# A change to a kernel

A Trainium2 kernel in raw Bass. Each change is traced through the code before it is run; then its result is given, and at the end why.

## The inputs

From the reference program:

~~~python
kernel_name = 'mk_gps_d1_gnn_r32_c95ee0'
~~~

The reference program's inputs, by name, type and shape:

~~~text
x: float32 [625, 256]
src: int32 [20000]
dst: int32 [20000]
L0_gnn_Wq: float32 [256, 256]
L0_gnn_bq: float32 [256]
L0_gnn_Wk: float32 [256, 256]
L0_gnn_bk: float32 [256]
L0_gnn_Wv: float32 [256, 256]
L0_gnn_bv: float32 [256]
L0_gnn_Wskip: float32 [256, 256]
L0_gnn_bskip: float32 [256]
L0_gnn_gamma: float32 [256]
L0_gnn_beta_ln: float32 [256]
L0_mix_w_qkv: float32 [1536, 256]
L0_mix_w_out: float32 [256, 512]
L0_mix_b_out: float32 [256]
L0_ffn_ln1_w: float32 [256]
L0_ffn_ln2_w: float32 [256]
L0_ffn_wq: float32 [256, 256]
L0_ffn_wk: float32 [128, 256]
L0_ffn_wv: float32 [128, 256]
L0_ffn_wo: float32 [256, 256]
L0_ffn_router_w: float32 [8, 256]
L0_ffn_w1: float32 [8, 682, 256]
L0_ffn_w2: float32 [8, 256, 682]
L0_ffn_w3: float32 [8, 682, 256]
~~~

## The kernel

This version passes the check below. Parts that the changes do not touch are left out, as marked.

~~~python
import numpy as np
import concourse.bass as bass
from concourse import mybir
from contextlib import ExitStack
fp32 = mybir.dt.float32
bf16 = mybir.dt.bfloat16
fp16 = mybir.dt.float16
i32 = mybir.dt.int32
u32 = mybir.dt.uint32
ALU = mybir.AluOpType
ACT = mybir.ActivationFunctionType
AX = mybir.AxisListType
N, D = 625, 256
NT, TP = 5, 125
KC = D // 128
# ... lines 16 to 23 stand in the diff
HH = HID // 2
# ... lines 25 to 28 left out
EPS = 1e-5
EPS_RMS = 1e-6
BIG = 1e30
def build(nc, x, edge_groups, edge_src, edge_dst, w_gnn, b_gnn_qk, b_gnn_vs, w_mix_kv, w_mix_q,
# ... lines 33 to 37 left out
    with ctx:
        def sb(name, shape, dt=fp32):
            return ctx.enter_context(nc.sbuf_tensor(name, shape, dt))
        def sem(name):
            return ctx.enter_context(nc.semaphore(name))
        W13 = sb("W13", [128, NE, KC, 2 * HID])
        W2 = sb("W2", [128, NE, 2 * HC, D])
        w2_flat = W2[:, :, :, :].rearrange("p e k d -> p (e k d)")
        kvc = w2_flat[:, 0:5120].rearrange("p (i n) -> p i n", i=NT)
        wgnn = w2_flat[:, 5120:7168].rearrange("p (k n) -> p k n", k=KC)
        wkv = w2_flat[:, 7168:9216].rearrange("p (k n) -> p k n", k=KC)
        wmq = w2_flat[:, 9216:10240].rearrange("p (e n) -> p e n", e=4)
        wmo = w2_flat[:, 10240:11264].rearrange("p (e n) -> p e n", e=4)
        M1 = w2_flat[:, 11264:12288].rearrange("p (e n) -> p e n", e=4)
        NLATE = 5
        late_flat = W13[:, NE - NLATE:NE, :, :].rearrange("p e k n -> p (e k n)")
        VS = late_flat[0:TP, 0:2560].rearrange("p (i n) -> p i n", i=NT)
        gqkT = late_flat[:, 2560:5060].rearrange("p (m n) -> p m n", m=4)
# ... lines 56 to 62 stand in the diff
        zrow = late_flat[:, 12565:12821]
        rowv = late_flat[0:TP, 12821:13589].rearrange("p (k n) -> p k n", k=3)
        gamma, beta, bout = (rowv[:, k, :] for k in range(3))
        CM = sb("CM", [128, 4352])
        AT = CM[0:TP, 0:1250].rearrange("p (u j n) -> p u j n", u=2, j=NT)
# ... lines 68 to 71 left out
        zero16 = CM[:, 3926:4182].bitcast(fp16)
        xblk = CM[:, 0:512].rearrange("p (u n) -> p u n", u=2)
        xTb = CM[:, 512:1024].rearrange("p (u k n) -> p u k n", u=2, k=KC)
        gb = CM[:, 1024:1024 + 4 * HH].rearrange("p (u j n) -> p u j n", u=2, j=2)
# ... lines 76 to 93 stand in the diff
        dsti = ER[0:TP, 1120:1280].bitcast(i32)
        srci = ER[0:TP, 1280:1440].bitcast(i32)
        iota16 = ER[0:TP, 1440:1756].bitcast(fp16)[:, 0:N]
        xnT = sb("xnT", [128, KC, N])
        xn = sb("xn", [TP, NT, D])
        x1 = sb("x1", [TP, NT, D])
        hrow = sb("hrow", [TP, NT, D])
# ... lines 101 to 107 left out
        ident = cf[:, 0:128]
# ... lines 109 to 114 left out
        causal = cbf[0:TP, 384:384 + TP]
# ... lines 116 to 123 stand in the diff
        rkv = sb("rkv", [TP, NT, 8])
        gmm = sb("gmm", [NG, 2])
        crow = sb("crow", [1, 512])
        rr = sb("rr", [1, 920])
# ... lines 128 to 130 left out
        rd = sb("rd", [TP, 4])
        mn2 = sb("mn2", [TP, 20])
        den2 = sb("den2", [TP, 20])
        rt = sb("rt", [TP, 864])
        rti = sb("rti", [TP, 64], u32)
        blki = sb("blki", [1, 32], i32)
        ps = ctx.enter_context(nc.psum_tensor("ps", [128, 8, 512], fp32))
        def flat(b, n=1024):
            return ps[:, b:b + (n + 511) // 512, :].rearrange("p b n -> p (b n)")[:, 0:n]
        ld_x, ld_const, ld_edges, ld_gnn, ld_mix, ld_ffn, ld_rows = (
            sem(n) for n in ("ld_x", "ld_const", "ld_edges", "ld_gnn", "ld_mix", "ld_ffn", "ld_rows"))
        ld_w, ld_late, xg_zeroed = sem("ld_w"), sem("ld_late"), sem("xg_zeroed")
        link_dve, link_pool = sem("link_dve"), sem("link_pool")
# ... lines 144 to 164 stand in the diff
        qkv_used = sem("qkv_used")
        S2_ps, max2_done, exp2_done, ET_ps, ET_done, AV2_done, y_done, O2_used = (
            sem(n) for n in ("S2_ps", "max2_done", "exp2_done", "ET_ps", "ET_done", "AV2_done",
                             "y_done", "O2_used"))
        yT_ps, yT_done, wo_ps, x2_done = (sem(n) for n in ("yT_ps", "yT_done", "wo_ps", "x2_done"))
        ms3, r3, flat_done, flatT_ps, flatT_done, logit_ps = (
            sem(n) for n in ("ms3", "r3", "flat_done", "flatT_ps", "flatT_done", "logit_ps"))
        rmax_done, rexp_done, sel_done, rank_ps, blk_done, slot_done, scattered = (
            sem(n) for n in ("rmax_done", "rexp_done", "sel_done", "rank_ps", "blk_done", "slot_done",
                             "scattered"))
        xblk_ld = [sem("xblk_ld0"), sem("xblk_ld1")]
        y_stored, last_y_stored, y_free = sem("y_stored"), sem("last_y_stored"), sem("y_free")
        mxT_ps, mxT_done, ab_ps, silu_done, g_done, gT_ps, gT_copied, y_ps, y_copied = (
            sem(n) for n in ("mxT_ps", "mxT_done", "ab_ps", "silu_done", "g_done", "gT_ps",
# ... lines 179 to 184 stand in the diff
            sp.dma_start(X, x.rearrange("(i p) c -> p i c", p=TP)).then_inc(ld_x, 16)
            sp.dma_start(cf[:, :], c_f32).then_inc(ld_const, 16)
            sp.dma_start(edgesg, edge_groups).then_inc(ld_edges, 16)
            sp.dma_start(crow[:, :], c_row).then_inc(ld_edges, 16)
            sp.dma_start(dsti, edge_dst).then_inc(ld_edges, 16)
            sp.dma_start(srci, edge_src).then_inc(ld_edges, 16)
            sp.dma_start(iota16, c_iota.partition_broadcast(TP)).then_inc(ld_edges, 16)
# ... lines 192 to 194 left out
            sp.dma_start(wkv, w_mix_kv).then_inc(ld_mix, 16)
            sp.dma_start(wmq, w_mix_q).then_inc(ld_mix, 16)
            sp.dma_start(wmo, w_mix_out).then_inc(ld_mix, 16)
# ... lines 198 to 201 left out
            sp.dma_start(wqkv, w_ffn_qkv).then_inc(ld_ffn, 16)
# ... lines 203 to 215 stand in the diff
                    sp.dma_start(W2[:, e, HC * j:HC * j + 2, :],
# ... lines 217 to 220 left out
            sp.wait_ge(var2, 1)
# ... lines 222 to 237 left out
        def _(pool):
            steps = [0]
            def link(ins):
                steps[0] += 1
                ins.then_inc(link_pool, 1)
                pool.wait_ge(link_pool, steps[0])
            nc.gpsimd.memset(powm[:, :], -0.5).then_inc(consts_set, 1)
            nc.gpsimd.memset(zero16, 0.0).then_inc(consts_set, 1)
            nc.gpsimd.memset(zrow, 0.0).then_inc(consts_set, 1)
# ... lines 247 to 271 stand in the diff
                for i in range(NT):
                    nc.gpsimd.indirect_dma_start(
                        xg, bass.IndirectOffsetOnAxis(rti[:, 40 + 5 * k + i:41 + 5 * k + i], 0),
                        hrow[:, i, :], None).then_inc(scattered, 16)
# ... lines 276 to 292 left out
        def _(act):
            for i in range(NT):
                act.wait_ge(xnT_ps, i + 1)
                nc.scalar.copy(xnT[:, :, i * TP:(i + 1) * TP],
                               ps[:, i % 2, 0:256].rearrange("p (k n) -> p k n", k=KC)[:, :, 0:TP]).then_inc(xnT_done, 1)
            act.wait_ge(bq_scaled, 1)
            for j in range(8):
                m, (a, b) = j // 2, HALVES[j % 2]
# ... lines 301 to 324 stand in the diff
                    act.wait_ge(AV_done, n - 1)
                nc.scalar.copy(AT[:, n % 2, :, :],
                               flat(4)[0:TP, 0:640].rearrange("p (j n) -> p j n", j=NT)[:, :, 0:TP]).then_inc(AT_done, 1)
            for n in range(20):
                act.wait_ge(S_used, n + 1)
                nc.scalar.activation(E[:, n % 3, :], E[:, n % 3, :], ACT.Exp,
# ... lines 331 to 336 stand in the diff
            nc.scalar.activation(VS[:, :, D:512], VS[:, :, D:512], ACT.Gelu).then_inc(gelu_done, 1)
# ... lines 338 to 366 left out
            for n in range(20):
# ... lines 368 to 372 left out
                nc.scalar.activation(E[:, n % 3, 0:w], flat(2 * (n % 2))[0:TP, 0:w], ACT.Exp,
                                     bias=mn2[:, n:n + 1], scale=1.0,
                                     accum_out=den2[:, n:n + 1]).then_inc(exp2_done, 1)
# ... lines 376 to 416 left out
        def _(pe):
# ... lines 418 to 423 left out
            for i in range(NT):
                pe.wait_ge(xn_done, i + 1)
# ... lines 426 to 431 stand in the diff
                m, (a, b) = j // 2, HALVES[j % 2]
                if j >= 4:
                    pe.wait_ge(qk_done, j - 3)
                for k in range(KC):
# ... lines 436 to 512 stand in the diff
                pe.wait_ge(A_done, n + 1)
# ... lines 514 to 519 left out
            for n in range(20):
# ... lines 521 to 524 left out
                for a, b in ((0, 512), (512, N)):
                    ins = nc.tensor.matmul(flat(2 * (n % 2))[0:TP, a:b], gqkT[r:r + 64, h // 2, i * TP:(i + 1) * TP],
                                           gqkT[r:r + 64, 2 + h // 2, a:b], start=True, stop=True)
# ... lines 528 to 539 stand in the diff
            gnn_AV(17)
            gnn_T(19)
            gnn_AV(18)
# ... lines 543 to 548 stand in the diff
                    pe.wait_ge(hT_done, i - 1)
                two_transposes(i % 2, hrow[:, i, :]).then_inc(hT_ps, 1)
# ... lines 551 to 603 left out
            for n in range(20):
# ... lines 605 to 612 left out
                for a, b in zip(edges, edges[1:]):
                    b1 = min(b, 512)
                    last = b == w
# ... lines 616 to 721 left out
        def _(dve):
            steps = [0]
            def link(ins):
                steps[0] += 1
                ins.then_inc(link_dve, 1)
                dve.wait_ge(link_dve, steps[0])
            def stats(src):
                for i in range(NT):
                    ins = nc.vector.bn_stats(st[:, i, :], src[:, i, :])
                link(ins)
# ... lines 732 to 738 stand in the diff
            nc.vector.tensor_reduce(gmm[:, 0:1], edgesg, AX.X, ALU.min)
            nc.vector.tensor_reduce(gmm[:, 1:2], edgesg, AX.X, ALU.max).then_inc(gmm_done, 1)
            dve.wait_ge(rstd1, 1)
            for i in range(NT):
                nc.vector.tensor_scalar(xn[:, i, :], X[:, i, :], mv[:, i, 0:1], rstd[:, i:i + 1],
                                        ALU.subtract, ALU.mult).then_inc(xn_done, 1)
            nc.vector.tensor_copy(srcf, srci)
            link(nc.vector.tensor_copy(dstf, dsti))
# ... lines 747 to 768 stand in the diff
            link(nc.vector.tensor_reduce(rr[:, 705:710], r3_, AX.X, ALU.max))
            link(nc.vector.tensor_scalar(rr[:, 710:715], rr[:, 700:705], -1.0, float(NG), ALU.mult, ALU.add))
            link(nc.vector.tensor_scalar(rr[:, 710:715], rr[:, 710:715], float(NG - 1), None, ALU.min))
            link(nc.vector.tensor_scalar(rr[:, 715:720], rr[:, 710:715], 1.0, None, ALU.add))
            link(nc.vector.tensor_tensor(rr[:, 715:720], rr[:, 715:720], rr[:, 705:710], ALU.max))
# ... lines 774 to 822 stand in the diff
                                               scalar=0.0, op0=ALU.mult, op1=ALU.add,
                                               accum_out=den[:, n:n + 1]).then_inc(A_done, 1)
            def gnn_out(i):
                dve.wait_ge(A_done, 4 * i + 4)
# ... lines 827 to 842 stand in the diff
                                               in1=edge_mask[:, i, :], scale=1.0, scalar=3e38, op0=ALU.add, op1=ALU.min,
# ... lines 844 to 855 stand in the diff
                ins = nc.vector.scalar_tensor_tensor(out=hrow[:, i, :], in0=VS[:, i, D:512], scalar=mv[:, i, 0:1],
                                                     in1=gamma, op0=ALU.subtract, op1=ALU.mult)
            link(ins)
            for i in range(NT):
# ... lines 860 to 877 stand in the diff
                qk = ps[0:TP, 2 + i % 2, 0:384].rearrange("p (h s c) -> p h s c", h=6, s=2)
# ... lines 879 to 918 left out
            for i in range(NT):
# ... lines 920 to 926 stand in the diff
                                               op0=ALU.mult, op1=ALU.mult).then_inc(flat_done, 1)
# ... lines 928 to 1012 left out
def laid_out(a):
# ... lines 1014 to 1024 left out
    w13 = np.concatenate([a[f + "w1"], a[f + "w3"]], axis=1)
    ident = np.eye(128, dtype=np.float32)
# ... lines 1027 to 1040 left out
    cos, sin = np.cos(freqs), np.sin(freqs)
# ... lines 1042 to 1051 stand in the diff
        x_in=a["x"],
# ... lines 1053 to 1066 left out
        w13=w13.transpose(0, 2, 1).reshape(NE, KC, 128, 2 * HID).transpose(2, 0, 1, 3),
# ... lines 1068 to 1072 left out
        c_row=c_row,
# ... lines 1074 to 1084 left out
~~~

## The check

Each version is built for the chip and then run in the instruction-level simulator with its race detector on. The run must end, and the outputs must be finite and agree with the reference within bounds. A version can fail by a data race, a semaphore race, a deadlock, NaN or inf, wrong values, a read of memory that it has not written, or a refusal by the build. The simulator fills memory that was never written with NaN and refuses most reads of bytes that still belong to an earlier tile.

## Change 1, to the kernel above

~~~diff
--- before.py
+++ after.py
@@ -16,8 +16,9 @@
 H, C = 4, 64
 EDGES = 20000
 ET = EDGES // TP
-EG = 4
+EG = 5
 NG = ET // EG
+SLOTS = 4
 MH = 8
 MI = MH * C
 NE, HID = 8, 682
@@ -56,7 +57,7 @@
         edge_mask = late_flat[:, 5060:6624].bitcast(bf16)[0:TP, 0:3125].rearrange("p (i n) -> p i n", i=NT)
         X = late_flat[0:TP, 6624:7904].rearrange("p (i n) -> p i n", i=NT)
         cnt = late_flat[0:TP, 7904:11029].rearrange("p (i n) -> p i n", i=NT)
-        edgesg = late_flat[0:NG, 7904:8404].bitcast(i32)
+        edgesg = late_flat[0:NG, 7904:7904 + EG * TP].bitcast(i32)
         dbd = late_flat[:, 11029:11541].rearrange("p (e n) -> p e n", e=4)
         bvs = late_flat[0:TP, 11541:12053]
         M2 = late_flat[:, 12053:12565].rearrange("p (k n) -> p k n", k=KC)
@@ -76,18 +77,17 @@
         hTb = CM[:, 2390:2390 + 768].rearrange("p (j k n) -> p j k n", j=2, k=HC)
         yb = CM[:, 3158:3158 + 512].rearrange("p (u n) -> p u n", u=2)
         sl = CM[:, 3670:3670 + 2 * HH].rearrange("p (j n) -> p j n", j=2)
-        RING = sb("RING", [128, 3140])
-        ring16 = RING[:, 0:EG * 384].bitcast(fp16)
-        oh_src = ring16[0:TP, 0:EG * 640].rearrange("p (s n) -> p s n", s=EG)
-        oh_dst = ring16[0:TP, EG * 640:EG * 768].rearrange("p (s n) -> p s n", s=EG)
-        QKT = RING[:, 0:1875].rearrange("p (m n) -> p m n", m=3)
-        Vc = RING[0:TP, 1875:1875 + 640].rearrange("p (i n) -> p i n", i=NT)
-        qkr = RING[0:TP, 2515:2515 + 384]
-        Y1 = RING[0:TP, 0:1280].rearrange("p (i n) -> p i n", i=NT)
-        Y2 = RING[0:TP, 1280:2560].rearrange("p (i n) -> p i n", i=NT)
+        NEARLY = 3
+        ring = W13[:, 0:NEARLY, :, :].rearrange("p e k n -> p (e k n)")[0:TP, 0:SLOTS * EG * 384].bitcast(fp16)
+        ring = ring.rearrange("p (s k n) -> p s k n", s=SLOTS, k=EG)
+        QKV_MEM = sb("QKV_MEM", [128, 3140])
+        QKT = QKV_MEM[:, 0:1875].rearrange("p (m n) -> p m n", m=3)
+        Vc = QKV_MEM[0:TP, 1875:1875 + 640].rearrange("p (i n) -> p i n", i=NT)
+        qkr = QKV_MEM[0:TP, 2515:2515 + 384]
+        Y1 = QKV_MEM[0:TP, 0:1280].rearrange("p (i n) -> p i n", i=NT)
+        Y2 = QKV_MEM[0:TP, 1280:2560].rearrange("p (i n) -> p i n", i=NT)
         ER = sb("ER", [128, 1888])
         E = ER[0:TP, 0:1875].rearrange("p (s n) -> p s n", s=3)
-        sq = ER[0:TP, 0:1024]
         dstf = ER[0:TP, 0:160]
         srcf = ER[0:TP, 160:320]
         dstrel = ER[0:TP, 320:1120].rearrange("p (b t) -> p b t", b=NT)
@@ -116,8 +116,8 @@
         powm = sb("powm", [TP, 80])
         st = sb("st", [TP, NT, 6])
         mv = sb("mv", [TP, NT, 2])
-        v_eps = sb("v_eps", [TP, NT])
-        rstd = sb("rstd", [TP, NT])
+        v_eps = sb("v_eps", [TP, 2 * NT])
+        rstd = sb("rstd", [TP, 2 * NT])
         wmean = sb("wmean", [128, 32])
         ss = sb("ss", [TP, NT, 16])
         ssp = sb("ssp", [TP, NT, 8])
@@ -144,21 +144,20 @@
         consts_set = sem("consts_set")
         var1, rstd1, xn_done, xnT_ps, xnT_done = (
             sem(n) for n in ("var1", "rstd1", "xn_done", "xnT_ps", "xnT_done"))
-        bq_scaled, qk_ps, qk_done, vs_ps, vs_done = (
-            sem(n) for n in ("bq_scaled", "qk_ps", "qk_done", "vs_ps", "vs_done"))
+        bq_scaled, qk_ps, qk_done, vs_ps, vs_copied, vs_done = (
+            sem(n) for n in ("bq_scaled", "qk_ps", "qk_done", "vs_ps", "vs_copied", "vs_done"))
         gmm_done, gmm_ps, range_done = sem("gmm_done"), sem("gmm_ps"), sem("range_done")
         oh_built, oh_used, cnt_ps, cnt_done, mask_done = (
             sem(n) for n in ("oh_built", "oh_used", "cnt_ps", "cnt_done", "mask_done"))
-        wkv_centred, kv_ps, kv_copied, sq_done, sq_used, ssp_done, rkv_done, kv_normed = (
-            sem(n) for n in ("wkv_centred", "kv_ps", "kv_copied", "sq_done", "sq_used", "ssp_done",
-                             "rkv_done", "kv_normed"))
+        wmean_done, wkv_centred, kv_ps, kv_copied, sq_done, kv_normed, mix_ps, mix_used = (
+            sem(n) for n in ("wmean_done", "wkv_centred", "kv_ps", "kv_copied", "sq_done", "kv_normed", "mix_ps",
+                             "mix_used"))
         dots_ps, dbd_done, M1_ps, M1_done, M2_ps, M2_done = (
             sem(n) for n in ("dots_ps", "dbd_done", "M1_ps", "M1_done", "M2_ps", "M2_done"))
         xb_done, S_ps, S_used, exp_done, A_done, AT_ps, AT_done, AV_done, O_used, gelu_done = (
             sem(n) for n in ("xb_done", "S_ps", "S_used", "exp_done", "A_done", "AT_ps", "AT_done",
                              "AV_done", "O_used", "gelu_done"))
-        agg_done, varg, rstdg, var2, r2, ms2, hr = (
-            sem(n) for n in ("agg_done", "varg", "rstdg", "var2", "r2", "ms2", "hr"))
+        agg_done, varg, rstdg, var2, r2 = (sem(n) for n in ("agg_done", "varg", "rstdg", "var2", "r2"))
         h_done, hT_ps, hT_done, qkv_ps, qkr_done, vc_done, qkT_ps, qkT_done, qkr_used = (
             sem(n) for n in ("h_done", "hT_ps", "hT_done", "qkv_ps", "qkr_done", "vc_done", "qkT_ps",
                              "qkT_done", "qkr_used"))
@@ -179,6 +178,7 @@
                              "gT_copied", "y_ps", "y_copied"))
         y_gathered, out_done, out_stored = sem("y_gathered"), sem("out_done"), sem("out_stored")
         block = ctx.enter_context(nc.Block())
+        MIX_OUT = (9, 11, 13, 15, 17)
         HALVES = ((0, 313), (313, 625))
         @block.sync
         def _(sp):
@@ -203,13 +203,16 @@
             sp.dma_start(wo[:, :, :], w_ffn_o).then_inc(ld_ffn, 16)
             sp.dma_start(wr[:, :, :], w_router).then_inc(ld_ffn, 16)
             sp.dma_start(ln1c[:, :], ln1_col).then_inc(ld_ffn, 16)
-            for e in range(NE - NLATE):
+            for e in range(NEARLY, NE - NLATE):
                 sp.dma_start(W13[:, e, :, :], w13[:, e, :, :]).then_inc(ld_w, 16)
             sp.wait_ge(consts_set, 3)
             sp.dma_start(xg.rearrange("(p j) c -> p j c", p=128),
                          zrow.unsqueeze(1).to_broadcast([128, NB, D])).then_inc(xg_zeroed, 16)
             sp.dma_start(yg.rearrange("(p j) c -> p j c", p=128),
                          zrow.unsqueeze(1).to_broadcast([128, MAXB, D])).then_inc(xg_zeroed, 16)
+            sp.wait_ge(cnt_ps, NT)
+            for e in range(NEARLY):
+                sp.dma_start(W13[:, e, :, :], w13[:, e, :, :]).then_inc(ld_w, 16)
             sp.wait_ge(M2_done, 1)
             for e in range(NE):
                 for j in range(2):
@@ -247,25 +250,43 @@
             nc.gpsimd.memset(dbd, 0.0).then_inc(consts_set, 1)
             pool.wait_ge(consts_set, 4)
             pool.wait_ge(var1, 1)
-            nc.gpsimd.tensor_tensor(rstd[:, :], v_eps[:, :], powm[:, 0:NT], ALU.pow).then_inc(rstd1, 1)
+            nc.gpsimd.tensor_tensor(rstd[:, 0:NT], v_eps[:, 0:NT], powm[:, 0:NT], ALU.pow).then_inc(rstd1, 1)
             pool.wait_ge(ld_gnn, 48)
             nc.gpsimd.tensor_scalar(bqk[:, 0:2], bqk[:, 0:2], -1.0 / 8.0, 0.0, ALU.mult, ALU.add).then_inc(bq_scaled, 1)
+            pool.wait_ge(wmean_done, 1)
+            wk3 = wkv.rearrange("p k (h c) -> p (k h) c", c=C)
+            nc.gpsimd.tensor_tensor(wk3, wk3, wmean[:, :].unsqueeze(2).to_broadcast([128, 32, C]),
+                                    ALU.subtract).then_inc(wkv_centred, 1)
+            for i in range(NT):
+                pool.wait_ge(vs_copied, i + 1)
+                nc.gpsimd.tensor_tensor(VS[:, i, :], VS[:, i, :], bvs, ALU.add).then_inc(vs_done, 1)
             pool.wait_ge(ld_rows, 32)
             pool.wait_ge(ld_x, 16)
             link(nc.gpsimd.tensor_tensor(beta, beta, bout, ALU.add))
             for i in range(NT):
                 nc.gpsimd.tensor_tensor(x1[:, i, :], X[:, i, :], beta, ALU.add).then_inc(xb_done, 1)
-            pool.wait_ge(ssp_done, 1)
-            nc.gpsimd.tensor_tensor(rkv[:, :, :].rearrange("p i h -> p (i h)"),
-                                    ssp[:, :, :].rearrange("p i h -> p (i h)"), powm[:, 0:40], ALU.pow).then_inc(rkv_done, 1)
+            def mask(i):
+                pool.wait_ge(cnt_done, 2 * i + 2)
+                nc.gpsimd.tensor_scalar(edge_mask[:, i, :], cnt[:, i, :], 0.0, BIG, ALU.is_equal,
+                                        ALU.mult).then_inc(mask_done, 1)
+            for i in range(NT - 1):
+                mask(i)
+            pool.wait_ge(sq_done, NT)
+            link(nc.gpsimd.tensor_scalar(ss[:, :, :], ss[:, :, :], 1.0 / C, EPS, ALU.mult, ALU.add))
+            link(nc.gpsimd.tensor_tensor(ssp[:, :, :], ss[:, :, 0:8], ss[:, :, 8:16], ALU.mult))
+            link(nc.gpsimd.tensor_tensor(rkv[:, :, :].rearrange("p i h -> p (i h)"),
+                                         ssp[:, :, :].rearrange("p i h -> p (i h)"), powm[:, 0:40], ALU.pow))
+            for i in range(NT):
+                kk = kvc[0:TP, i, 0:512].rearrange("p (h c) -> p h c", c=C)
+                nc.gpsimd.tensor_tensor(kk, kk, rkv[:, i, :].unsqueeze(2).to_broadcast([TP, MH, C]),
+                                        ALU.mult).then_inc(kv_normed, 1)
+            mask(NT - 1)
             pool.wait_ge(varg, 1)
-            nc.gpsimd.tensor_tensor(rstd[:, :], v_eps[:, :], powm[:, 0:NT], ALU.pow).then_inc(rstdg, 1)
+            nc.gpsimd.tensor_tensor(rstd[:, 0:NT], v_eps[:, 0:NT], powm[:, 0:NT], ALU.pow).then_inc(rstdg, 1)
             pool.wait_ge(var2, 1)
-            nc.gpsimd.tensor_tensor(rstd[:, :], v_eps[:, :], powm[:, 0:NT], ALU.pow).then_inc(r2, 1)
-            pool.wait_ge(ms2, 1)
-            nc.gpsimd.tensor_tensor(rt[:, 0:NT], rt[:, 5:10], powm[:, 0:NT], ALU.pow).then_inc(hr, 1)
+            nc.gpsimd.tensor_tensor(rstd[:, :], v_eps[:, :], powm[:, 0:2 * NT], ALU.pow).then_inc(r2, 1)
             pool.wait_ge(ms3, 1)
-            nc.gpsimd.tensor_tensor(rstd[:, :], v_eps[:, :], powm[:, 0:NT], ALU.pow).then_inc(r3, 1)
+            nc.gpsimd.tensor_tensor(rstd[:, 0:NT], v_eps[:, 0:NT], powm[:, 0:NT], ALU.pow).then_inc(r3, 1)
             pool.wait_ge(slot_done, 1)
             pool.wait_ge(xg_zeroed, 32)
             for k in range(2):
@@ -301,24 +322,34 @@
                 act.wait_ge(qk_ps, j + 1)
                 nc.scalar.activation(gqkT[:, m, a:b], ps[:, 2 + j % 4, 0:b - a], ACT.Identity,
                                      bias=bqk[:, m:m + 1], scale=-0.125 if m < 2 else 1.0).then_inc(qk_done, 1)
-            for b in range(NT):
+            def cnt_copy(b):
                 act.wait_ge(cnt_ps, b + 1)
                 if b == 0:
                     act.wait_ge(range_done, 1)
-                nc.scalar.copy(cnt[:, b, 0:512], ps[0:TP, b, :]).then_inc(cnt_done, 1)
-            nc.scalar.copy(cnt[:, 0:4, 512:N], ps[0:TP, 5, 0:4 * 113].rearrange("p (b n) -> p b n", b=4)).then_inc(cnt_done, 1)
-            nc.scalar.copy(cnt[:, 4, 512:N], ps[0:TP, 6, 0:113]).then_inc(cnt_done, 1)
-            for i in range(NT):
-                kv = flat(2 * (i % 2))[0:TP, :]
+                nc.scalar.copy(cnt[:, b, 0:512], ps[0:TP, 0, :]).then_inc(cnt_done, 1)
+                nc.scalar.copy(cnt[:, b, 512:N], ps[0:TP, 1, 0:N - 512]).then_inc(cnt_done, 1)
+            def kv_copy(i):
+                kv = flat(2 + 2 * (i % 2))[0:TP, :]
                 act.wait_ge(kv_ps, i + 1)
                 nc.scalar.copy(kvc[0:TP, i, :], kv).then_inc(kv_copied, 1)
-                if i:
-                    act.wait_ge(sq_used, i)
-                nc.scalar.activation(sq, kv, ACT.Square).then_inc(sq_done, 1)
-            act.wait_ge(M1_ps, 1)
-            nc.scalar.copy(M1, flat(5).rearrange("p (e n) -> p e n", e=4)).then_inc(M1_done, 1)
-            act.wait_ge(M2_ps, 1)
-            nc.scalar.copy(M2[:, :, :].rearrange("p k n -> p (k n)"), ps[:, 7, :]).then_inc(M2_done, 1)
+                act.wait_ge(kv_copied, i + 1)
+                for g in range(2 * MH):
+                    ins = nc.scalar.activation(kv[:, C * g:C * (g + 1)], kv[:, C * g:C * (g + 1)], ACT.Square,
+                                               accum_out=ss[:, i, g:g + 1])
+                ins.then_inc(sq_done, 1)
+            cnt_copy(0)
+            for i in range(NT):
+                act.wait_ge(vs_ps, i + 1)
+                nc.scalar.copy(VS[:, i, :], ps[0:TP, 6 + i % 2, :]).then_inc(vs_copied, 1)
+            cnt_copy(1)
+            kv_copy(0)
+            kv_copy(1)
+            cnt_copy(2)
+            kv_copy(2)
+            kv_copy(3)
+            cnt_copy(3)
+            kv_copy(4)
+            cnt_copy(4)
             def gnn_AT(n):
                 act.wait_ge(AT_ps, n + 1)
                 if n >= 2:
@@ -331,6 +362,13 @@
                                      bias=mn[:, n:n + 1], scale=-1.0).then_inc(exp_done, 1)
                 if n >= 2:
                     gnn_AT(n - 2)
+                if n in (4, 5):
+                    act.wait_ge(M1_ps, n - 3)
+                    nc.scalar.copy(M1[:, 2 * (n - 4):2 * (n - 3), :],
+                                   ps[:, 7, :].rearrange("p (e n) -> p e n", e=2)).then_inc(M1_done, 1)
+                if n == 7:
+                    act.wait_ge(M2_ps, 1)
+                    nc.scalar.copy(M2.rearrange("p k n -> p (k n)"), ps[:, 7, :]).then_inc(M2_done, 1)
             gnn_AT(18)
             gnn_AT(19)
             act.wait_ge(agg_done, NT)
@@ -426,6 +464,11 @@
                 if i >= 2:
                     pe.wait_ge(xnT_done, i - 1)
                 two_transposes(i % 2, xn[:, i, :]).then_inc(xnT_ps, 1)
+            pe.wait_ge(gmm_done, 1)
+            for k in range(2):
+                ins = nc.tensor.matmul(ps[0:1, 7, NG * k:NG * (k + 1)], gmm[:, k:k + 1], ident[0:NG, 0:NG],
+                                       start=True, stop=True)
+            ins.then_inc(gmm_ps, 1)
             pe.wait_ge(ld_gnn, 48)
             pe.wait_ge(xnT_done, NT)
             for j in range(8):
@@ -436,77 +479,105 @@
                     ins = nc.tensor.matmul(ps[:, 2 + j % 4, 0:b - a], wgnn[:, k, 128 * m:128 * (m + 1)],
                                            xnT[:, k, a:b], start=(k == 0), stop=(k == KC - 1))
                 ins.then_inc(qk_ps, 1)
-            for i in range(NT):
+            seq = pe.alloc_register("pe_tiles")
+            slot = pe.alloc_register("pe_slot")
+            pe.reg_mov(seq, 0)
+            pe.reg_mov(slot, 0)
+            big, small = ps[:, 0, :], ps[:, 1, 0:N - 512]
+            def zeros(start):
+                nc.tensor.matmul(big, zero16[:, 0:128], zero16, start=start, stop=not start)
+                return nc.tensor.matmul(small, zero16[:, 0:128], zero16[:, 0:N - 512], start=start, stop=not start)
+            def count(b):
+                first = pe.value_load(rangei[0:1, 0, b:b + 1], min_val=0, max_val=NG - 1)
+                last = pe.value_load(rangei[0:1, 1, b:b + 1], min_val=1, max_val=NG)
+                if b:
+                    pe.wait_ge(cnt_done, 2 * b)
+                zeros(True)
+                with pe.Fori(first, last):
+                    done = pe.snap(seq, min_val=0, max_val=NT * ET)
+                    r = ring[:, bass.ds(pe.snap(slot, min_val=0, max_val=SLOTS - 1), 1), :, :].rearrange("p a k n -> p (a k) n")
+                    for k in range(EG):
+                        pe.wait_ge(oh_built, done + (k + 1))
+                        nc.tensor.matmul(big, r[:, k, 640:768], r[:, k, 0:512], start=False, stop=False)
+                        nc.tensor.matmul(small, r[:, k, 640:768], r[:, k, 512:N], start=False,
+                                         stop=False).then_inc(oh_used, 1)
+                    pe.reg_add(seq, seq, EG)
+                    pe.reg_add(slot, slot, 1)
+                    pe.reg_mod(slot, slot, SLOTS)
+                zeros(False).then_inc(cnt_ps, 1)
+            def mix_kv(i):
                 if i >= 2:
-                    pe.wait_ge(vs_done, i - 1)
+                    pe.wait_ge(sq_done, i - 1)
+                for j in range(2):
+                    for k in range(KC):
+                        ins = nc.tensor.matmul(ps[0:TP, 2 + 2 * (i % 2) + j, :], xnT[:, k, i * TP:(i + 1) * TP],
+                                               wkv[:, k, 512 * j:512 * (j + 1)], start=(k == 0), stop=(k == KC - 1))
+                ins.then_inc(kv_ps, 1)
+            pe.wait_ge(range_done, 1)
+            pe.wait_ge(consts_set, 4)
+            count(0)
+            for i in range(NT):
+                if i >= 2:
+                    pe.wait_ge(vs_copied, i - 1)
                 for k in range(KC):
                     ins = nc.tensor.matmul(ps[0:TP, 6 + i % 2, :], xnT[:, k, i * TP:(i + 1) * TP],
                                            wgnn[:, k, 512:1024], start=(k == 0), stop=(k == KC - 1))
                 ins.then_inc(vs_ps, 1)
-            pe.wait_ge(gmm_done, 1)
-            for k in range(2):
-                ins = nc.tensor.matmul(ps[0:1, 0, 40 * k:40 * k + 40], gmm[:, k:k + 1], ident[0:NG, 0:NG],
-                                       start=True, stop=True)
-            ins.then_inc(gmm_ps, 1)
-            pe.wait_ge(range_done, 1)
-            pe.wait_ge(qk_done, 8)
-            pe.wait_ge(vs_done, NT)
-            pe.wait_ge(consts_set, 4)
-            seq = pe.alloc_register("pe_tiles")
-            pe.reg_mov(seq, 0)
-            for b in range(NT):
-                big = ps[:, b, :]
-                small = ps[:, 5, b * 113:b * 113 + 113] if b < 4 else ps[:, 6, 0:113]
-                def zeros(start):
-                    nc.tensor.matmul(big, zero16[:, 0:128], zero16, start=start, stop=not start)
-                    return nc.tensor.matmul(small, zero16[:, 0:128], zero16[:, 0:113], start=start, stop=not start)
-                first = pe.value_load(rangei[0:1, 0, b:b + 1], min_val=0, max_val=NG - 1)
-                last = pe.value_load(rangei[0:1, 1, b:b + 1], min_val=1, max_val=NG)
-                zeros(True)
-                with pe.Fori(first, last):
-                    done = pe.snap(seq, min_val=0, max_val=NT * ET)
-                    for k in range(EG):
-                        pe.wait_ge(oh_built, done + (k + 1))
-                        nc.tensor.matmul(big, oh_dst[:, k, :], oh_src[:, k, 0:512], start=False, stop=False)
-                        nc.tensor.matmul(small, oh_dst[:, k, :], oh_src[:, k, 512:N], start=False,
-                                         stop=False).then_inc(oh_used, 1)
-                    pe.reg_add(seq, seq, EG)
-                zeros(False).then_inc(cnt_ps, 1)
+            count(1)
             pe.wait_ge(ld_mix, 48)
             pe.wait_ge(wkv_centred, 1)
-            pe.wait_ge(cnt_done, NT + 2)
-            for i in range(NT):
-                if i >= 2:
-                    pe.wait_ge(sq_done, i - 1)
-                for j in range(2):
-                    for k in range(KC):
-                        ins = nc.tensor.matmul(ps[0:TP, 2 * (i % 2) + j, :], xnT[:, k, i * TP:(i + 1) * TP],
-                                               wkv[:, k, 512 * j:512 * (j + 1)], start=(k == 0), stop=(k == KC - 1))
-                ins.then_inc(kv_ps, 1)
-            pe.wait_ge(kv_normed, NT)
-            for p in range(4):
-                for i in range(NT):
-                    ins = nc.tensor.matmul(ps[:, 4, 128 * p:128 * (p + 1)],
-                                           kvc[0:TP, i, 512 + 128 * p:512 + 128 * (p + 1)],
-                                           kvc[0:TP, i, 128 * p:128 * (p + 1)], start=(i == 0), stop=(i == NT - 1))
-            ins.then_inc(dots_ps, 1)
-            pe.wait_ge(dbd_done, 1)
-            for p in range(4):
-                ins = nc.tensor.matmul(ps[:, 5 + p // 2, 256 * (p % 2):256 * (p % 2) + 256], dbd[:, p, :],
-                                       wmo[:, p, :], start=True, stop=True)
-            ins.then_inc(M1_ps, 1)
-            pe.wait_ge(M1_done, 1)
-            for m in range(KC):
+            pe.wait_ge(qk_done, 8)
+            mix_kv(0)
+            mix_kv(1)
+            count(2)
+            mix_kv(2)
+            mix_kv(3)
+            count(3)
+            mix_kv(4)
+            count(4)
+            pe.wait_ge(cnt_done, 2 * NT)
+            pe.wait_ge(sq_done, NT)
+            pe.wait_ge(vs_done, NT)
+            def mix_dots():
+                pe.wait_ge(kv_normed, NT)
                 for p in range(4):
-                    ins = nc.tensor.matmul(ps[:, 7, 256 * m:256 * (m + 1)], wmq[:, p, 128 * m:128 * (m + 1)],
-                                           M1[:, p, :], start=(p == 0), stop=(p == 3))
-            ins.then_inc(M2_ps, 1)
-            pe.wait_ge(M2_done, 1)
+                    for i in range(NT):
+                        ins = nc.tensor.matmul(ps[:, 7, 128 * p:128 * (p + 1)],
+                                               kvc[0:TP, i, 512 + 128 * p:512 + 128 * (p + 1)],
+                                               kvc[0:TP, i, 128 * p:128 * (p + 1)], start=(i == 0), stop=(i == NT - 1))
+                ins.then_inc(dots_ps, 1)
+            def mix_M1(half):
+                if half:
+                    pe.wait_ge(M1_done, 1)
+                else:
+                    pe.wait_ge(dbd_done, 1)
+                for p in (2 * half, 2 * half + 1):
+                    ins = nc.tensor.matmul(ps[:, 7, 256 * (p % 2):256 * (p % 2) + 256], dbd[:, p, :],
+                                           wmo[:, p, :], start=True, stop=True)
+                ins.then_inc(M1_ps, 1)
+            def mix_M2():
+                pe.wait_ge(M1_done, 2)
+                for m in range(KC):
+                    for p in range(4):
+                        ins = nc.tensor.matmul(ps[:, 7, 256 * m:256 * (m + 1)], wmq[:, p, 128 * m:128 * (m + 1)],
+                                               M1[:, p, :], start=(p == 0), stop=(p == 3))
+                ins.then_inc(M2_ps, 1)
+            def mix_out(i):
+                if i:
+                    pe.wait_ge(mix_used, i)
+                else:
+                    pe.wait_ge(M2_done, 1)
+                for k in range(KC):
+                    ins = nc.tensor.matmul(ps[0:TP, 7, 0:256], xnT[:, k, i * TP:(i + 1) * TP], M2[:, k, :],
+                                           start=(k == 0), stop=(k == KC - 1))
+                ins.then_inc(mix_ps, 1)
             def gnn_AV(n):
                 i, h = n // 4, n % 4
                 pe.wait_ge(AT_done, n + 1)
+                if h == 0 and i:
+                    pe.wait_ge(O_used, i)
                 for j in range(NT):
-                    ins = nc.tensor.matmul(ps[0:TP, 6 + i % 2, C * h:C * (h + 1)], AT[:, n % 2, j, :],
+                    ins = nc.tensor.matmul(ps[0:TP, 6, C * h:C * (h + 1)], AT[:, n % 2, j, :],
                                            VS[:, j, C * h:C * (h + 1)], start=(j == 0), stop=(j == NT - 1))
                 ins.then_inc(AV_done, 1)
             def gnn_T(n):
@@ -528,12 +599,14 @@
                 ins.then_inc(S_ps, 1)
                 if n >= 2:
                     gnn_T(n - 2)
-                if h == 0:
-                    if i >= 2:
-                        pe.wait_ge(O_used, i - 1)
-                    for k in range(KC):
-                        nc.tensor.matmul(ps[0:TP, 6 + i % 2, 256:512], xnT[:, k, i * TP:(i + 1) * TP], M2[:, k, :],
-                                         start=(k == 0), stop=(k == KC - 1))
+                if n == 2:
+                    mix_dots()
+                if n in (4, 5):
+                    mix_M1(n - 4)
+                if n == 7:
+                    mix_M2()
+                if n in MIX_OUT:
+                    mix_out(MIX_OUT.index(n))
                 if n >= 3:
                     gnn_AV(n - 3)
             gnn_T(18)
@@ -543,6 +616,7 @@
             gnn_AV(19)
             pe.wait_ge(ld_ffn, 64)
             pe.wait_ge(S_used, 20)
+            pe.wait_ge(mix_used, NT)
             for i in range(NT):
                 pe.wait_ge(h_done, i + 1)
                 if i >= 2:
@@ -732,7 +806,7 @@
                 for i in range(NT):
                     ins = nc.vector.bn_aggr(mv[:, i, :], st[:, i, :])
                 link(ins)
-                return nc.vector.tensor_scalar(v_eps[:, :], mv[:, :, 1], EPS, None, ALU.add)
+                return nc.vector.tensor_scalar(v_eps[:, 0:NT], mv[:, :, 1], EPS, None, ALU.add)
             dve.wait_ge(ld_x, 16)
             stats(X).then_inc(var1, 1)
             dve.wait_ge(ld_edges, 80)
@@ -747,22 +821,23 @@
             for b in range(NT):
                 ins = nc.vector.tensor_scalar(dstrel[:, b, :], dstf, float(TP * b), None, ALU.subtract)
             link(ins)
-            for i in range(NT):
-                dve.wait_ge(vs_ps, i + 1)
-                nc.vector.tensor_tensor(VS[:, i, :], ps[0:TP, 6 + i % 2, :], bvs, ALU.add).then_inc(vs_done, 1)
+            dve.wait_ge(ld_mix, 48)
+            link(nc.vector.tensor_reduce(wmean[:, :], wkv.rearrange("p k (h c) -> p (k h) c", c=C), AX.X, ALU.add))
+            nc.vector.tensor_scalar(wmean[:, :], wmean[:, :], 1.0 / C, None, ALU.mult).then_inc(wmean_done, 1)
             dve.wait_ge(gmm_ps, 1)
-            g = rr[:, 0:80].rearrange("p (k g) -> p k g", k=2)
-            link(nc.vector.tensor_copy(rr[:, 0:80], ps[0:1, 0, 0:80]))
-            r1 = rr[:, 80:280].rearrange("p (b g) -> p b g", b=NT)
-            r2_ = rr[:, 280:480].rearrange("p (b g) -> p b g", b=NT)
-            lo = crow[:, 0:200].rearrange("p (b g) -> p b g", b=NT)
-            hi = crow[:, 200:400].rearrange("p (b g) -> p b g", b=NT)
-            up = crow[:, 400:440].unsqueeze(1).to_broadcast([1, NT, NG])
-            down_ = crow[:, 440:480].unsqueeze(1).to_broadcast([1, NT, NG])
+            g = rr[:, 0:2 * NG].rearrange("p (k g) -> p k g", k=2)
+            link(nc.vector.tensor_copy(rr[:, 0:2 * NG], ps[0:1, 7, 0:2 * NG]))
+            bg = NT * NG
+            r1 = rr[:, 80:80 + bg].rearrange("p (b g) -> p b g", b=NT)
+            r2_ = rr[:, 280:280 + bg].rearrange("p (b g) -> p b g", b=NT)
+            lo = crow[:, 0:bg].rearrange("p (b g) -> p b g", b=NT)
+            hi = crow[:, 200:200 + bg].rearrange("p (b g) -> p b g", b=NT)
+            up = crow[:, 400:400 + NG].unsqueeze(1).to_broadcast([1, NT, NG])
+            down_ = crow[:, 440:440 + NG].unsqueeze(1).to_broadcast([1, NT, NG])
             nc.vector.tensor_tensor(r1, hi, g[:, 0:1, :].to_broadcast([1, NT, NG]), ALU.is_ge)
             link(nc.vector.tensor_tensor(r2_, lo, g[:, 1:2, :].to_broadcast([1, NT, NG]), ALU.is_le))
             link(nc.vector.tensor_tensor(r1, r1, r2_, ALU.mult))
-            r3_ = rr[:, 480:680].rearrange("p (b g) -> p b g", b=NT)
+            r3_ = rr[:, 480:480 + bg].rearrange("p (b g) -> p b g", b=NT)
             nc.vector.tensor_tensor(r2_, r1, down_, ALU.mult)
             link(nc.vector.tensor_tensor(r3_, r1, up, ALU.mult))
             nc.vector.tensor_reduce(rr[:, 700:705], r2_, AX.X, ALU.max)
@@ -774,49 +849,39 @@
             nc.vector.tensor_copy(rangei[:, :, :].rearrange("p k b -> p (k b)"), rr[:, 710:720]).then_inc(range_done, 1)
             dve.wait_ge(range_done, 1)
             seq = dve.alloc_register("dve_tiles")
+            slot = dve.alloc_register("dve_slot")
             dve.reg_mov(seq, 0)
-            dve.sem_inc(oh_used, EG)
+            dve.reg_mov(slot, 0)
+            dve.sem_inc(oh_used, SLOTS * EG)
             for b in range(NT):
                 first = dve.value_load(rangei[0:1, 0, b:b + 1], min_val=0, max_val=NG - 1)
                 last = dve.value_load(rangei[0:1, 1, b:b + 1], min_val=1, max_val=NG)
                 with dve.Fori(first, last) as gi:
                     done = dve.snap(seq, min_val=0, max_val=NT * ET)
+                    r = ring[:, bass.ds(dve.snap(slot, min_val=0, max_val=SLOTS - 1), 1), :, :].rearrange("p a k n -> p (a k) n")
                     for k in range(EG):
                         dve.wait_ge(oh_used, done + (k + 1))
-                        nc.vector.tensor_scalar(oh_src[:, k, 0:N], iota16, srcf[:, bass.ds(EG * gi + k, 1)], None,
+                        nc.vector.tensor_scalar(r[:, k, 0:N], iota16, srcf[:, bass.ds(EG * gi + k, 1)], None,
                                                 ALU.is_equal)
-                        nc.vector.tensor_scalar(oh_dst[:, k, :], iota16[:, 0:128],
+                        nc.vector.tensor_scalar(r[:, k, 640:768], iota16[:, 0:128],
                                                 dstrel[:, b, bass.ds(EG * gi + k, 1)], None,
                                                 ALU.is_equal).then_inc(oh_built, 1)
                     dve.reg_add(seq, seq, EG)
-            dve.wait_ge(ld_mix, 48)
-            link(nc.vector.tensor_reduce(wmean[:, :], wkv.rearrange("p k (h c) -> p (k h) c", c=C), AX.X, ALU.add))
-            link(nc.vector.tensor_scalar(wmean[:, :], wmean[:, :], 1.0 / C, None, ALU.mult))
-            wk3 = wkv.rearrange("p k (h c) -> p (k h) c", c=C)
-            nc.vector.tensor_tensor(wk3, wk3, wmean[:, :].unsqueeze(2).to_broadcast([128, 32, C]),
-                                    ALU.subtract).then_inc(wkv_centred, 1)
-            dve.wait_ge(cnt_done, NT + 2)
-            for i in range(NT):
-                nc.vector.tensor_scalar(edge_mask[:, i, :], cnt[:, i, :], 0.0, BIG, ALU.is_equal, ALU.mult)
-            for i in range(NT):
-                dve.wait_ge(sq_done, i + 1)
-                nc.vector.tensor_reduce(ss[:, i, :], sq.rearrange("p (h c) -> p h c", c=C), AX.X, ALU.add).then_inc(sq_used, 1)
-            dve.wait_ge(sq_used, NT)
-            link(nc.vector.tensor_scalar(ss[:, :, :], ss[:, :, :], 1.0 / C, EPS, ALU.mult, ALU.add))
-            nc.vector.tensor_tensor(ssp[:, :, :], ss[:, :, 0:8], ss[:, :, 8:16], ALU.mult).then_inc(ssp_done, 1)
-            dve.wait_ge(rkv_done, 1)
-            dve.wait_ge(kv_copied, NT)
-            for i in range(NT):
-                kk = kvc[0:TP, i, 0:512].rearrange("p (h c) -> p h c", c=C)
-                nc.vector.tensor_tensor(kk, kk, rkv[:, i, :].unsqueeze(2).to_broadcast([TP, MH, C]),
-                                        ALU.mult).then_inc(kv_normed, 1)
-            dve.wait_ge(dots_ps, 1)
-            dve.wait_ge(consts_set, 4)
-            for r in (0, 64):
-                ins = nc.vector.tensor_scalar(dbd[r:r + 64, :, r:r + 64],
-                                              ps[r:r + 64, 4, :].rearrange("p (e n) -> p e n", e=4)[:, :, r:r + 64],
-                                              1.0 / N, None, ALU.mult)
-            ins.then_inc(dbd_done, 1)
+                    dve.reg_add(slot, slot, 1)
+                    dve.reg_mod(slot, slot, SLOTS)
+            dve.wait_ge(cnt_done, 2 * NT)
+            def mix_dbd():
+                dve.wait_ge(dots_ps, 1)
+                dve.wait_ge(consts_set, 4)
+                for r in (0, 64):
+                    ins = nc.vector.tensor_scalar(dbd[r:r + 64, :, r:r + 64],
+                                                  ps[r:r + 64, 7, :].rearrange("p (e n) -> p e n", e=4)[:, :, r:r + 64],
+                                                  1.0 / N, None, ALU.mult)
+                ins.then_inc(dbd_done, 1)
+            def mix_add(i):
+                dve.wait_ge(mix_ps, i + 1)
+                dve.wait_ge(xb_done, i + 1)
+                nc.vector.tensor_tensor(x1[:, i, :], ps[0:TP, 7, 0:256], x1[:, i, :], ALU.add).then_inc(mix_used, 1)
             def gnn_weigh(n):
                 dve.wait_ge(exp_done, n + 1)
                 nc.vector.tensor_tensor_reduce(out=E[:, n % 3, :], in0=E[:, n % 3, :], in1=cnt[:, n // 4, :], scale=1.0,
@@ -827,16 +892,15 @@
                 link(nc.vector.tensor_scalar(rd[:, :], den[:, 4 * i:4 * i + 4], 1e-16, None, ALU.add))
                 link(nc.vector.reciprocal(rd[:, :], rd[:, :]))
                 dve.wait_ge(AV_done, 4 * i + 4)
-                o = ps[0:TP, 6 + i % 2, :]
-                link(nc.vector.tensor_tensor(hrow[:, i, :].rearrange("p (h c) -> p h c", c=C),
-                                             o[:, 0:256].rearrange("p (h c) -> p h c", c=C),
-                                             rd[:, :].unsqueeze(2).to_broadcast([TP, H, C]), ALU.mult))
+                nc.vector.tensor_tensor(hrow[:, i, :].rearrange("p (h c) -> p h c", c=C),
+                                        ps[0:TP, 6, 0:256].rearrange("p (h c) -> p h c", c=C),
+                                        rd[:, :].unsqueeze(2).to_broadcast([TP, H, C]), ALU.mult).then_inc(O_used, 1)
+                dve.wait_ge(O_used, i + 1)
                 nc.vector.tensor_tensor(VS[:, i, D:512], VS[:, i, D:512], hrow[:, i, :], ALU.add).then_inc(agg_done, 1)
-                dve.wait_ge(xb_done, NT)
-                nc.vector.tensor_tensor(x1[:, i, :], o[:, 256:512], x1[:, i, :], ALU.add).then_inc(O_used, 1)
             for n in range(20):
                 i = n // 4
                 dve.wait_ge(S_ps, n + 1)
+                dve.wait_ge(mask_done, i + 1)
                 if n >= 3:
                     dve.wait_ge(AT_ps, n - 2)
                 nc.vector.tensor_tensor_reduce(out=E[:, n % 3, :], in0=flat(2 * (n % 2))[0:TP, 0:N],
@@ -844,12 +908,16 @@
                                                accum_out=mn[:, n:n + 1]).then_inc(S_used, 1)
                 if n:
                     gnn_weigh(n - 1)
-                if n % 4 == 3 and n > 4:
+                if n == 3:
+                    mix_dbd()
+                if n in MIX_OUT:
+                    mix_add(MIX_OUT.index(n))
+                if n % 4 == 2 and n > 4:
                     gnn_out(i - 1)
             gnn_weigh(19)
             gnn_out(NT - 1)
             dve.wait_ge(gelu_done, 1)
-            dve.wait_ge(O_used, NT)
+            dve.wait_ge(mix_used, NT)
             stats(VS[:, :, D:512]).then_inc(varg, 1)
             dve.wait_ge(rstdg, 1)
             for i in range(NT):
@@ -860,18 +928,15 @@
                 ins = nc.vector.scalar_tensor_tensor(out=x1[:, i, :], in0=hrow[:, i, :], scalar=rstd[:, i:i + 1],
                                                      in1=x1[:, i, :], op0=ALU.mult, op1=ALU.add)
             link(ins)
-            stats(x1).then_inc(var2, 1)
+            stats(x1)
+            nc.vector.tensor_scalar(v_eps[:, NT:2 * NT], mv[:, :, 1], 1.0 + EPS_RMS, EPS * EPS_RMS, ALU.mult,
+                                    ALU.add).then_inc(var2, 1)
             dve.wait_ge(r2, 1)
-            link(nc.vector.tensor_tensor(rt[:, 10:15], rstd[:, :], rstd[:, :], ALU.mult))
-            link(nc.vector.tensor_tensor(rt[:, 15:20], rt[:, 10:15], mv[:, :, 1], ALU.mult))
-            nc.vector.tensor_scalar(rt[:, 5:10], rt[:, 15:20], EPS_RMS, None, ALU.add).then_inc(ms2, 1)
+            for i in range(NT):
+                nc.vector.tensor_scalar(hrow[:, i, :], x1[:, i, :], mv[:, i, 0:1], rstd[:, NT + i:NT + i + 1],
+                                        ALU.subtract, ALU.mult).then_inc(h_done, 1)
             for i in range(NT):
                 nc.vector.tensor_scalar(xn[:, i, :], x1[:, i, :], mv[:, i, 0:1], rstd[:, i:i + 1], ALU.subtract, ALU.mult)
-            dve.wait_ge(hr, 1)
-            link(nc.vector.tensor_tensor(rt[:, 20:25], rt[:, 0:5], rstd[:, :], ALU.mult))
-            for i in range(NT):
-                nc.vector.tensor_scalar(hrow[:, i, :], x1[:, i, :], mv[:, i, 0:1], rt[:, 20 + i:21 + i],
-                                        ALU.subtract, ALU.mult).then_inc(h_done, 1)
             rot = rt[:, 64:64 + 768].rearrange("p (k n) -> p k n", k=2)
             for i in range(NT):
                 dve.wait_ge(qkv_ps, i + 1)
@@ -920,7 +985,7 @@
                 ins = nc.vector.tensor_tensor_reduce(out=hrow[:, i, :], in0=xn[:, i, :], in1=xn[:, i, :], scale=1.0 / D,
                                                      scalar=0.0, op0=ALU.mult, op1=ALU.add, accum_out=rt[:, 30 + i:31 + i])
             link(ins)
-            nc.vector.tensor_scalar(v_eps[:, :], rt[:, 30:35], EPS_RMS, None, ALU.add).then_inc(ms3, 1)
+            nc.vector.tensor_scalar(v_eps[:, 0:NT], rt[:, 30:35], EPS_RMS, None, ALU.add).then_inc(ms3, 1)
             dve.wait_ge(r3, 1)
             for i in range(NT):
                 nc.vector.scalar_tensor_tensor(out=hrow[:, i, :], in0=xn[:, i, :], scalar=rstd[:, i:i + 1], in1=ln2,
@@ -1042,10 +1107,10 @@
     c_rope = np.stack([np.concatenate([cos, cos], 1), np.concatenate([-sin, sin], 1)])
     c_row = np.zeros((1, 512), np.float32)
     b = np.arange(NT)
-    c_row[0, 0:200] = np.repeat(TP * b, NG)
-    c_row[0, 200:400] = np.repeat(TP * b + TP - 1, NG)
-    c_row[0, 400:440] = np.arange(NG) + 1
-    c_row[0, 440:480] = NG - np.arange(NG)
+    c_row[0, 0:NT * NG] = np.repeat(TP * b, NG)
+    c_row[0, 200:200 + NT * NG] = np.repeat(TP * b + TP - 1, NG)
+    c_row[0, 400:400 + NG] = np.arange(NG) + 1
+    c_row[0, 440:440 + NG] = NG - np.arange(NG)
     c_row[0, 480:480 + NB] = np.arange(NB)
     c_row[0, 500:508] = 2 * np.arange(8) + 1
     return dict(
~~~

### Trace

1. Hunks in order.
   - EG 4→5, so NG 40→32; SLOTS=4. `edgesg` becomes 32 rows of 625 words.
   - The one-hot ring moves from RING into W13 experts 0..2; RING becomes `QKV_MEM`; `sq` goes.
   - `v_eps` and `rstd` grow to 10 columns.
   - Semaphores `vs_copied`, `wmean_done`, `mix_ps`, `mix_used` appear; `sq_used`, `ssp_done`, `rkv_done`, `ms2`, `hr` go.
   - SP: W13[0..2] loads wait for `cnt_ps >= NT`.
   - Pool takes the wkv centring, VS bias add, masks, K normalisation and a 10-wide pow.
   - ACT: counts drain from banks 0/1, kv from 2..5, VS from 6/7; squares go in place with `accum_out`; M1/M2 copies go inside the exp loop.
   - PE: gmm in bank 7, `count(b)` interleaved with vs and kv, the mix chain in bank 7, AV in bank 6 only.
   - DVE: ring slots, `mix_dbd`, `mix_add`, `gnn_out` at n%4==2, a closed form for the RMS scale.
   - Host: `c_row` uses NG.

2. Ring size. SLOTS*EG*384 = 7680 words; three experts hold 3*2*1364 = 8184. As fp16 this is 15360 = 4*5*768. Columns 0:625 and 640:768 are written by DVE and exactly these are read by PE; 625:640 is never read. `late_flat` starts at expert 3, so nothing else lives there. `range(NEARLY, NE - NLATE)` is range(3,3), empty, so experts 0,1,2 still load in that order. SBUF growth is two 5-word columns, minor.

3. Ring credit. DVE starts with `sem_inc(oh_used, 20)`. Tile t waits `oh_used >= t+1`: tiles 0..19 go free; tile 20 needs 21, meaning PE used tile 0, the same slot 0, k=0. Tile 100 needs 101, or 81 uses, so tile 80 has been used. Both sides advance `slot` modulo 4 after five tiles, over identical ranges from `rangei`, so slots agree across b. PE waits `oh_built >= done+k+1`; the increment rides on the second DVE write, and DVE is strict FIFO. Closed.

4. W13 reload. SP waits `cnt_ps` 5, which rides on the closing zero matmul of count(4). The Trainium skill's TensorE page says matmuls complete in program order, so all ring reads precede it. Every DVE ring write precedes an `oh_built` that PE waited for. No printed earlier consumer needs `ld_w`, and the next printed SP wait is for `M2_done`, so the block causes no cycle.

5. Range code. `edgesg` ends at 7904+625 = 8529, overlapping `cnt`; DVE's reads finish before `range_done`, which `cnt_copy(0)` awaits. rr fields: g 0:64, r1 80:240, r2_ 280:440, r3_ 480:640, all below 700. crow fields 0:160, 200:360, 400:432, 440:472 match the host. Largest edge column is 5*31+4 = 159. The host shaping of `edge_groups` is left out.

6. Banks up to the GNN loop. gmm goes to bank 7 after the transposes; DVE copies it before `range_done`, which PE awaits before vs tile 1 writes bank 7. count(0) takes banks 0/1 after `xnT_done` 5. count(b) waits `cnt_done` 2b, both copies of b-1. vs tiles wait `vs_copied` i-1. kv tiles use banks 2,3 or 4,5 after `qk_done` 8; tile 2 waits `sq_done` 1, tile 4 waits 3. Before S and AT use banks 0..5, PE waits `cnt_done` 10 and `sq_done` 5. Bank 6 is free through `vs_done` 5.

7. In-place square: does ACT overwrite kv while its own copy reads it? `act.wait_ge(kv_copied, i + 1)` comes between. The 16 outputs are fp32, legal in PSUM, in disjoint 64-column pieces; `accum_out` fills ss[:, i, 0..15], all sixteen columns, before `sq_done`. ACT is FIFO, so the increment on the last covers the rest.

8. Pool operands. None is in PSUM: wkv, wmean, VS, bvs, cnt, edge_mask, ss, ssp, rkv, kvc. `wmean_done` follows the linked reduce and the `ld_mix` wait. VS add follows `vs_copied`, after `ld_gnn` 48. Pool step to step: ss, ssp and rkv are each linked before their reader. kvc is covered by `sq_done` 5, since each copy precedes its squares. mask(i) waits `cnt_done` 2i+2, two increments per block from one queue. The Trainium skill does not say whether the `is_equal` form is refused on GpSimd; it calls the engine slower for elementwise work, not barred from it.

9. Early cycle test. Pool waits first for `wmean_done`, from DVE after xn, which needs only `rstd1`, already issued by Pool. PE goes count(0), vs, count(1), kv 0,1, count(2), kv 2,3, count(3), kv 4, count(4); ACT drains in that same order. Pool's masks 0..3 need `cnt_done` 8, then `sq_done` 5, then mask 4 needs 10. DVE never waits on Pool while filling the ring. No cycle.

10. GNN loop, first trips. PE n=2: S(2), T(0) needing A_done 1 from DVE n=1, then `mix_dots` needing `kv_normed` 5. DVE n=3: `mix_dbd` reads bank 7 after `dots_ps`. PE n=4: M1(0) waits `dbd_done`; ACT n=4 copies it; PE n=5 waits `M1_done` 1 before reusing bank 7; ACT n=5 copies the second half. PE n=7: M2 waits `M1_done` 2; ACT n=7 copies M2. PE n=9: mix_out(0) waits `M2_done`. Every dependency points to an earlier trip or to an earlier place in the same trip.

11. Single bank 6: can AV(4) overwrite output that DVE still needs? AV(4), at PE n=7, waits `O_used` 1. DVE gives it in gnn_out(0) at n=6, needing `AV_done` 4 from PE n=6. That trip needs T(4), so A_done 5 from DVE n=5, and AT(3), which ACT makes at n=5. No circle. Last: gnn_out(3) at DVE n=18 needs AV(15) from PE n=18; AV(16) at PE n=19 waits `O_used` 4. gnn_out(4) follows the loop.

12. mix_out at 9,11,13,15,17: tile 1 at n=11 waits `mix_used` 1 from DVE n=9; tile 4 at 17 waits 4 from DVE n=15. `mix_add` awaits `mix_ps` and `xb_done`. x1 is read after `mix_used` 5. W2 is reloaded only after `M2_done`, when kvc, wkv, wmq, wmo and M1 have had their last reads; later trips need M2, held in the late area until `var2`.

13. RMS form. Old scale: rstd/sqrt(var/(var+e)+r). Product squared inverse is var + r(var+e) = var(1+r)+e*r, exactly the new line. `stats(x1)` returns an unlinked write of v_eps[0:5], but the later FIFO instruction carries `var2`; mv is already linked. Pow reads 10 written columns with powm[0:10]. hrow uses rstd[5+i]. The xn writes now follow the h_done increments; is an xn reader on another engine left uncovered? The first printed later read is DVE's `in0=xn, in1=xn`, many instructions on; lines 879 to 918 are left out.

14. E overlays iota16 and dstrel in ER: DVE writes E after `cnt_done` 10, which follows every one-hot built. Removing `sq` removes another ER alias, and no printed line still names it.

15. Forecast. No fault follows from the printed lines. The riskiest access is the early W13 reload over a four-slot ring, closed by `sp.wait_ge(cnt_ps, NT)`; next is the single AV bank, closed by `pe.wait_ge(O_used, i)`. What stays open is unseen: the `edge_groups` shape and the builder's view of dynamic ring slots and Pool compares. A pass is expected.

Verdict before the run: it passes the check (chance of passing: 82 in 100).

### Result

The version passed the check.

## Why change 1 passed

A near version failed with a data race:

~~~text
RaceCondition: Single-core race (core 0)
READ(W13) without proper synchronization with prior op WRITE(W13) which is DVE instruction #401, but this READ is only synchronized with DVE instructions through #400.
Prior Instruction I-3958 : DVE TensorScalarPtr wait:S[cnt_done]>=10 out=[dt.bfloat16@W13_set+26488:[[43648, 125], [1, 625]]] in=[dt.float32@W13_set+16088:[[21824, 125], [1, 625]], 0, 1000000000000000000000000000000] op0=AluOpType.is_equal reverse0=False op1=AluOpType.mult reverse1=False apply_transpose=False is_tensor_scalar_addr=False is_scalar_tensor_tensor=False is_tensor_tensor_scan=False negate_second_output=False 
[cut]
~~~

From that version to this one:

~~~diff
--- before.py
+++ after.py
@@ -266,4 +266,10 @@
             for i in range(NT):
                 nc.gpsimd.tensor_tensor(x1[:, i, :], X[:, i, :], beta, ALU.add).then_inc(xb_done, 1)
+            def mask(i):
+                pool.wait_ge(cnt_done, 2 * i + 2)
+                nc.gpsimd.tensor_scalar(edge_mask[:, i, :], cnt[:, i, :], 0.0, BIG, ALU.is_equal,
+                                        ALU.mult).then_inc(mask_done, 1)
+            for i in range(NT - 1):
+                mask(i)
             pool.wait_ge(sq_done, NT)
             link(nc.gpsimd.tensor_scalar(ss[:, :, :], ss[:, :, :], 1.0 / C, EPS, ALU.mult, ALU.add))
@@ -275,4 +281,5 @@
                 nc.gpsimd.tensor_tensor(kk, kk, rkv[:, i, :].unsqueeze(2).to_broadcast([TP, MH, C]),
                                         ALU.mult).then_inc(kv_normed, 1)
+            mask(NT - 1)
             pool.wait_ge(varg, 1)
             nc.gpsimd.tensor_tensor(rstd[:, 0:NT], v_eps[:, 0:NT], powm[:, 0:NT], ALU.pow).then_inc(rstdg, 1)
@@ -864,6 +871,4 @@
                     dve.reg_mod(slot, slot, SLOTS)
             dve.wait_ge(cnt_done, 2 * NT)
-            for i in range(NT):
-                nc.vector.tensor_scalar(edge_mask[:, i, :], cnt[:, i, :], 0.0, BIG, ALU.is_equal, ALU.mult)
             def mix_dbd():
                 dve.wait_ge(dots_ps, 1)
@@ -896,4 +901,5 @@
                 i = n // 4
                 dve.wait_ge(S_ps, n + 1)
+                dve.wait_ge(mask_done, i + 1)
                 if n >= 3:
                     dve.wait_ge(AT_ps, n - 2)
~~~

It could most easily have broken at `edge_mask`. The code keeps it right with a counted hand-off: Pool's mask write carries `.then_inc(mask_done, 1)`, and DVE runs `dve.wait_ge(mask_done, i + 1)` before the reduce with `in1=edge_mask[:, i, :]`. Masks are issued 0 to 4, so value i+1 covers tile i.

The near version had DVE write the masks with no increment. Its message names the write: bf16 offset 26488 = 2*(8184+5060), tile 0's mask, DVE #401. The READ is covered only through #400, and its instruction is cut. The reader is likely the n=0 `tensor_tensor_reduce`, on the same engine. The message's rule is that the read needs synchronisation with that write even so. The Trainium skill's VectorE page agrees that the DRAIN does not secure a same-engine read-after-write, though one intervening DVE op removed its measured staleness. Four mask writes stand in between here, so harm on the chip for this pair is unclear (not run).

The kernel before the change also wrote masks on DVE without an increment. There `dve.wait_ge(sq_used, NT)`, met by later DVE reduces, and the following `link` call protected them; moving the sums to ACT's `accum_out` and the linked step to Pool took those away.

The trace in hindsight. The forecast was right. No single step decided it: steps 3, 6, 10 and 11 close the ring and bank hand-offs, and their counts hold when recomputed. The trace missed the tested risk. Steps 8 and 9 check what the masks wait for (`cnt_done` 2i+2), but no step quotes `mask_done` or DVE's wait on it.

Step 9 is false in "needs only `rstd1`": DVE also waits `ld_x` 16 and `ld_edges` 80 before xn, and `ld_mix` 48 before `wmean`. Those are loads, so no cycle follows.

Step 13's xn readers and step 5's `edge_groups` shape rested on left-out lines. The pass settles for the checker that the build takes the Pool compare and the dynamic ring slots.

To carry over. When work is moved off an engine, list the semaphore waits that go with it and check whether they were also what ordered an earlier uncounted write on that engine with its later reader, as with `edge_mask` here.
